# A change to a kernel

A Trainium2 kernel in raw Bass. Each change is traced through the code before it is run; then its result is given, and at the end why.

## The inputs

The reference program's inputs, by name, type and shape:

~~~text
x: float32 [16, 128, 128]
ctx_1024: float32 [16, 128, 128]
g_xattn: float32 [2]
g_ffn: float32 [2]
L0_xattn_w_q: float32 [128, 128]
L0_xattn_b_q: float32 [128]
L0_xattn_w_k: float32 [128, 128]
L0_xattn_b_k: float32 [128]
L0_xattn_w_v: float32 [128, 128]
L0_xattn_b_v: float32 [128]
L0_xattn_w_o: float32 [128, 128]
L0_xattn_b_o: float32 [128]
L0_ffn_gate_w: float32 [128, 64]
L0_ffn_shared_gate_w: float32 [128, 1]
L0_ffn_shared_gate_up_w: float32 [128, 512]
L0_ffn_shared_down_w: float32 [256, 128]
L0_ffn_expert_gate_up_w: float32 [64, 128, 128]
L0_ffn_expert_down_w: float32 [64, 64, 128]
L1_xattn_Wq: float32 [128, 128]
L1_xattn_bq: float32 [128]
L1_xattn_Wk: float32 [128, 128]
L1_xattn_bk: float32 [128]
L1_xattn_Wv: float32 [128, 128]
L1_xattn_bv: float32 [128]
L1_xattn_Wo: float32 [128, 128]
L1_xattn_bo: float32 [128]
L1_ffn_W: float32 [128, 128]
L1_ffn_b: float32 [128]
L1_ffn_V_r: float32 [128, 32]
L1_ffn_C: float32 [128, 32]
~~~

## The kernel

This version passes the check below. Parts that the changes do not touch are left out, as marked.

~~~python
from contextlib import ExitStack
import numpy as np
import concourse.bass as bass
from concourse import mybir
F32 = mybir.dt.float32
F16 = mybir.dt.float16
BF16 = mybir.dt.bfloat16
I32 = mybir.dt.int32
I16 = mybir.dt.int16
ALU = mybir.AluOpType
ACT = mybir.ActivationFunctionType
AXX = mybir.AxisListType.X
P = 128
NB = 16
D = 128
T = NB * P
HEADS, DH = 16, 8
G = 4
J = 4
SCALE = float(DH) ** -0.5
EXPERTS, TOPK, CAP = 64, 8, 64
FE = 64
FS = 256
SLOTS = EXPERTS * CAP
EG = 16
NG = EXPERTS // EG
DIG = 8
# ... lines 28 to 34 stand in the diff
    c = np.zeros((P, NCONST), np.float32)
    p = np.arange(P)
    c[:, C_ID:C_ID + P] = np.eye(P)
    c[:, C_TRI:C_TRI + P] = p[:, None] < p[None, :]
    for j in range(J):
        c[:, C_QUAD + j] = p // 32 == j
    c[:, C_OWN:C_OWN + EG] = p[:, None] % EG == np.arange(EG)[None, :]
    c[:, C_DIG:C_DIG + DIG] = np.arange(DIG)
    c[:, C_TOK:C_TOK + NB] = p[:, None] + P * np.arange(NB)[None, :] + 1
    c[:, C_TOK8:C_TOK8 + NB] = TOPK * (p[:, None] + P * np.arange(NB)[None, :]) - TOPK * np.arange(NB)[None, :] - 1
    return c
def program(nc, x, ctx, consts, wqkvo, bcol, brow, gates, gate_w, sgu, sdown, egu, edown,
            ffn_wt, ffn_vt, ffn_ct, out):
    with ExitStack() as es:
        def sb(name, shape, dt=F32):
            return es.enter_context(nc.sbuf_tensor(name, shape, dt))
        def sem(name):
            return es.enter_context(nc.semaphore(name))
        bank = [es.enter_context(nc.psum_tensor(f"bank{i}", [P, 512], F32)) for i in range(8)]
# ... lines 54 to 59 left out
        NBO = 3 * D
        BIG = sb("BIG", [P, 8192])
        BR = BIG[:, 0:NBO]
        BR_rest = BIG[:, NBO:2 * NBO]
        BR_part = BIG[:, 2 * NBO:3 * NBO].bitcast(BF16).rearrange("p (k n) -> p k n", k=2)
        B3 = sb("B3", [P, NBO], BF16)
        GT = sb("GT", [P, 4])
        TH = sb("TH", [P, 4])
        ones_b = sb("ones_b", [P, P], BF16)
# ... lines 69 to 77 left out
        HL = sb("HL", [P, 2, 2, P], F16)
        SEL = sb("SEL", [P, 2, 2, G, P], F16)
        QS = sb("QS", [P, 512], F16)
        STORE_A = sb("STORE_A", [P, 2048])
        STORE_B = sb("STORE_B", [P, 2048])
        QM = STORE_A[:, :].bitcast(F16).rearrange("p (b g j q) -> p b g j q", b=2, g=G, j=J)
        KS = sb("KS", [P, 2, G, P], F16)
        VM = sb("VM", [P, 2, G, D])
        VM_p = VM[:, :, :, :].rearrange("p b g d -> p b (g d)")
        VM_blocks = [bass.AP(v.tensor, v.offset, [v.ap[0], [32, J], [D + DH, G], [1, DH]]) for v in (VM_p[:, 0, :], VM_p[:, 1, :])]
        NM = sb("NM", [P, G, J], BF16)
        E = STORE_B[:, :].rearrange("p (g n) -> p g n", g=G)
        RD = sb("RD", [P, D])
        CN = sb("CN", [P, 2, D])
        STATS = sb("STATS", [P, 2, 6])
        MV = sb("MV", [P, NB, 2])
        MV_now = sb("MV_now", [P, 2])
# ... lines 95 to 101 stand in the diff
        SGU = sb("SGU", [P, 2 * FS])
        SD = sb("SD", [P, 2, D])
        EGU = sb("EGU", [P, EXPERTS, 2 * FE])
        ED = sb("ED", [P, EXPERTS // 2, D])
        ROUTE = sb("ROUTE", [P, 4, NB, EXPERTS])
        LG = ROUTE[:, 0, :, :]
        LM = sb("LM", [P, NB, EXPERTS])
        MASK = sb("MASK", [P, NB, EXPERTS], BF16)
        POS = ROUTE[:, 1, :, :]
        COUNT = ROUTE[:, 2, :, :]
        SLOT3 = ROUTE[:, 3, :, :].rearrange("p n e -> p (n e)").bitcast(I16).rearrange("p (w n e) -> p w n e", w=2, n=NB)
        SLOT, HI = SLOT3[:, 0, :, :], SLOT3[:, 1, :, :]
        LOW = sb("LOW", [P, NB, EXPERTS], I16)
        TOP = sb("TOP", [P, NB, 8])
        SUMS = sb("SUMS", [P, NB])
        SG = sb("SG", [P, NB])
        HOT = BIG[:, :].bitcast(F16).rearrange("p (w n g s e) -> p w n g s e", w=2, n=NB, g=NG, s=DIG)
# ... lines 119 to 121 left out
        IDI = sb("IDI", [P, CH], I32)
        OWNP = sb("OWNP", [P, DIG, 2, EG])
        WD = sb("WD", [P, CH, 2])
        DST = sb("DST", [P, CH], I32)
        XG = STORE_A[:, :].rearrange("p (b s n) -> p b s n", b=2, s=DIG)
        TG = sb("TG", [P, 512])
        H1 = sb("H1", [P, 512])
        AH = sb("AH", [P, EG // 2, 2, CAP])
        YT = sb("YT", [P, DIG, DIG, EG // 2, 2])
        YS = ROUTE[:, :, :, :].rearrange("p a n e -> p (a n e)").rearrange("p (c d) -> p c d", d=D)
        TS_ = STORE_B[:, 0:1024].rearrange("p (c n) -> p c n", c=2)
        HS = STORE_B[:, 1024:2048].rearrange("p (c n) -> p c n", c=2)
        SH = sb("SH", [P, 4, D])
        PART = YS[:, 0:2 * TOPK, :].rearrange("p (b k) d -> p b (k d)", b=2)
        HALF = H1[:, :]
        QUARTER = TG[:, 0:256]
        YSUM = sb("YSUM", [P, 2, D])
        STATS_T = sb("STATS_T", [P, 2, 6])
        MV_T = sb("MV_T", [P, 2, 2])
# ... lines 141 to 146 stand in the diff
        WF = sb("WF", [P, D])
        FWT = sb("FWT", [P, D])
        FVC = sb("FVC", [32, 2, D])
        zrow = sb("zrow", [1, ROW])
        OT = EGU[:, 0:8, :].rearrange("p (b n) d -> p b n d", b=2)
        ld_con, ld_w, ld_b, ld_moe, ld_ffn = (sem(n) for n in ("ld_con", "ld_w", "ld_b", "ld_moe", "ld_ffn"))
        ld_shared = sem("ld_shared")
        ld_x = [sem(f"ld_x{m}") for m in range(4)]
        ld_w0, sel_zero, vm_zero, sel_set = sem("ld_w0"), sem("sel_zero"), sem("vm_zero"), sem("sel_set")
        cx_in = [sem("cx_in0"), sem("cx_in1")]
        const_set, dve_set, bias_mm, bias_set = sem("const_set"), sem("dve_set"), sem("bias_mm"), sem("bias_set")
        gates_done = sem("gates_done")
        max_mm, max_got, score_mm, exp_done, pv_mm = (sem(n) for n in ("max_mm", "max_got", "score_mm", "exp_done", "pv_mm"))
        xn_done, tr_mm, xc_done = sem("xn_done"), sem("tr_mm"), sem("xc_done")
        qk_mm, hi_done, split_done = sem("qk_mm"), sem("hi_done"), sem("split_done")
        qs_mm, q_stacked = sem("qs_mm"), sem("q_stacked")
        q_masked, q_masked3 = sem("q_masked"), sem("q_masked3")
        ks_mm, k_stacked = sem("ks_mm"), sem("k_stacked")
# ... lines 165 to 171 stand in the diff
            sem(n) for n in ("m_lg", "m_lgc", "m_top", "m_exp", "m_step", "m_mask", "m_less", "m_inv"))
        m_scan, m_w, m_dest, m_raw, m_slot = sem("m_scan"), sem("m_w"), sem("m_dest"), sem("m_raw"), sem("m_slot")
        m_pos, m_hot, m_ids, m_idx = sem("m_pos"), sem("m_hot"), sem("m_ids"), sem("m_idx")
        m_tab, m_tabw = sem("m_tab"), sem("m_tabw")
        g_in = [sem(f"g_in{g}") for g in range(NG)]
        g_tr, g_xt, g_up, g_tanh, g_h1, g_act, g_dn, g_yt, g_bk, g_ys, g_wd, g_own = (
            sem(n) for n in ("g_tr", "g_xt", "g_up", "g_tanh", "g_h1", "g_act", "g_dn", "g_yt", "g_bk", "g_ys", "g_wd", "g_own"))
        y_st = sem("y_st")
        h_mm, h_tanh, h_h1, h_act, h_dn, h_sh, h_x = (sem(n) for n in ("h_mm", "h_tanh", "h_h1", "h_act", "h_dn", "h_sh", "h_x"))
        p_in = [sem("p_in0"), sem("p_in1")]
        p_first, p_step, p_sum, p_x, p_stat, p_aggr, p_var, p_rs = (
            sem(n) for n in ("p_first", "p_step", "p_sum", "p_x", "p_stat", "p_aggr", "p_var", "p_rs"))
        f_mm, f_x = sem("f_mm"), sem("f_x")
        f_st = [sem("f_st0"), sem("f_st1")]
        x_v = x.rearrange("(n p) d -> p n d", p=P)
        ctx_v = ctx.rearrange("(n p) d -> n p d", p=P)
        out_v = out.rearrange("(m n p) d -> m p n d", p=P, n=4)
# ... lines 189 to 192 left out
        def wait(eng, semaphore, value):
            if isinstance(value, int) and value <= 0:
                return
            eng.wait_ge(semaphore, value)
        def over_batches(eng, layer, step, peeled=1):
# ... lines 198 to 207 left out
        def _(sp):
# ... lines 209 to 243 left out
            def parts_tile(i, p, n):
                if isinstance(n, int):
                    wait(sp, p_first, n - 1)
                else:
                    wait(sp, p_step, 2 * n - 7)
                sp.dma_start(PART[:, p, :], parts_v[i * 2 + p, :, :]).then_inc(p_in[p], 16)
            for p in range(2):
                parts_tile(0, p, p)
            for p in range(2):
                parts_tile(1, p, 2 + p)
                ctx_tile(1, p, NB + 2 + p, False)
            with sp.Fori(2, NB // 2) as i:
                for p in range(2):
                    parts_tile(i, p, i * 2 + p)
                    ctx_tile(i, p, i * 2 + (NB + p), False)
            for m in range(4):
                sp.wait_ge(f_x, m + 1)
                sp.dma_start(out_v[m], OT[:, m % 2, :, :]).then_inc(f_st[m % 2], 16)
            for s in f_st:
# ... lines 263 to 287 stand in the diff
                               ALU.add).then_inc(m_dest, 1)
            pool.wait_ge(m_exp, 4)
            pool.wait_ge(m_inv, 1)
            pool.tensor_tensor(TB[:, :, D:D + EXPERTS], LM[:, :, :],
                               SUMS[:, :].rearrange("p (n o) -> p n o", o=1).to_broadcast([P, NB, EXPERTS]),
                               ALU.mult).then_inc(m_w, 1)
            pool.wait_ge(zero_st, 16 * (NB + 1))
            pool.wait_ge(m_tabw, 32)
            for g in range(NG):
                pool.wait_ge(m_idx, 1)
                for s in range(DIG):
                    c = g * DIG + s
                    pool.indirect_dma_start(GA[:, c, :], None, table[:, :],
                                            bass.IndirectOffsetOnAxis(ap=IDI[:, c:c + 1], axis=0)).then_inc(g_in[g], 16)
            for g in range(NG):
                pool.wait_ge(g_wd, g + 1)
# ... lines 304 to 309 left out
            def tile_sum(i, p, n):
                pool.wait_ge(p_in[p], i * 16 + 16)
                wait(pool, p_sum, n - 2)
                pool.tensor_tensor(HALF[:, :], PART[:, p, 0:512], PART[:, p, 512:1024], ALU.add).then_inc(p_step, 1)
                pool.wait_ge(p_step, n * 2 - 3)
                pool.tensor_tensor(QUARTER[:, :], HALF[:, 0:256], HALF[:, 256:512], ALU.add).then_inc(p_step, 1)
                pool.wait_ge(p_step, n * 2 - 2)
                wait(pool, p_x, n - 1)
                pool.tensor_tensor(YSUM[:, p, :], QUARTER[:, 0:128], QUARTER[:, 128:256], ALU.add).then_inc(p_sum, 1)
            def tile_rsqrt(p, n):
                pool.wait_ge(p_var, n + 1)
                wait(pool, xn_done, n + (NB - 1))
                pool.tensor_tensor(RS_T[:, p, :], VAR_T[:, p, :], minus_half[:, 0:1], ALU.pow).then_inc(p_rs, 1)
            for p in range(2):
                tile_rsqrt(p, p)
                tile_sum(1, p, 2 + p)
            with pool.Fori(2, NB // 2) as i:
                for p in range(2):
                    tile_rsqrt(p, i * 2 + (p - 2))
# ... lines 329 to 336 stand in the diff
                pe.wait_ge(ld_w, 16)
                pe.wait_ge(ld_ffn, 48)
                for layer in range(2):
                    pe.matmul(bank[6][:, layer * D:(layer + 1) * D], BC[:, layer, 2:3].to_broadcast([P, P]),
                              W[:, layer, 3, :], start=True, stop=True)
                pe.matmul(bank[6][:, 2 * D:3 * D], FVC[:, 0, :], FVC[:, 1, :], start=True, stop=True).then_inc(bias_mm, 1)
            def transposes(layer, i, p, B, o=7):
                wait(pe, xn_done, B + 1)
                pe.wait_ge(cx_in[p], i * 16 + (NB // 2 * layer + 1) * 16)
                if o == 7:
                    wait(pe, split_done, B)
                    wait(pe, x_done, B - 3)
                pe.transpose(bank[o][:, 0:D], XN[:, p, :], ident)
                pe.transpose(bank[o][:, D:2 * D], CXB[:, p, :], ident).then_inc(tr_mm, 1)
            def v_project(layer, p, B, o=7):
                pe.matmul(bank[o][:, 0:D], XC[:, p, D:2 * D], W[:, layer, 2, :], start=True, stop=True).then_inc(v_mm, 1)
# ... lines 353 to 403 left out
            def o_project(layer, p, B, read, value):
# ... lines 405 to 408 left out
                pe.matmul(bank[7][:, 0:D], ones_b[:, :], B3[:, off:off + D], start=False, stop=True).then_inc(o_mm, 1)
# ... lines 410 to 423 left out
            def last_products(m):
                pe.wait_ge(e_xt, 4 + m + 1)
                for n in range(4):
# ... lines 427 to 429 left out
                    mm = pe.matmul(bank[m][:, n * P:(n + 1) * P], ones_b[:, :], B3[:, 2 * D:NBO],
# ... lines 431 to 433 left out
            def attention(layer):
# ... lines 435 to 445 left out
                    pe.wait_ge(sel_set, 1)
                q_stack(B0)
                pe.wait_ge(xc_done, B0 + 2)
                stack(1, ks_mm, 5)
                pe.wait_ge(v_done, B0 + 1)
                qk_project(layer, 1, B0 + 1, 6)
                if layer == 0:
                    pe.wait_ge(const_set, 9)
                pe.wait_ge(q_stacked, B0 + 1)
                q_stack(B0 + 1)
                max_pass(0, 0, B0)
                max_pass(0, 1, B0)
                scores(0, 0, B0)
                def step(i, p, B, last):
                    q = 1 - p
                    end = last and p == 1
# ... lines 462 to 468 stand in the diff
                            max_pass(q, g - 2, B + 1)
                        if g < 3:
# ... lines 471 to 476 stand in the diff
                            elif p == 0:
                                o_project(layer, q, B - 1, v_done, B + 2)
                            else:
                                o_project(layer, q, B - 1, x_done, B - 1)
                        if g > 0:
                            weighted(p, g - 1, B)
                        elif not first:
                            weighted(q, G - 1, B - 1)
                        if g == 0 and not end:
                            k_stack(B + 1)
                        if g == 0 and not last:
                            transposes(layer, i + 1, p, B + 2)
                        if g == 1 and not last:
                            qk_project(layer, p, B + 2)
                        if g == 1 and not end:
                            if last:
# ... lines 493 to 526 left out
            for t in range(7):
                pe.matmul(bank[6][:, (t + 1) * 64:512], ones_b[:, :], MASK[:, t:t + 1, :].to_broadcast([P, 7 - t, 64]),
# ... lines 529 to 532 left out
            for t in range(8):
                pe.matmul(bank[7][:, :], ones_b[:, :], MASK[:, t:t + 1, :].to_broadcast([P, 8, 64]),
# ... lines 535 to 547 left out
            for t in range(8, 15):
                pe.matmul(bank[7][:, (t - 7) * 64:512], ones_b[:, :], MASK[:, t:t + 1, :].to_broadcast([P, 15 - t, 64]),
# ... lines 550 to 555 left out
            def expert_in(g):
                pe.wait_ge(g_in[g], 16 * DIG)
                for h in range(2):
                    if g == 1:
                        pe.wait_ge(g_xt, h + 1)
                    elif g > 1:
# ... lines 562 to 622 left out
            expert_back(3)
            pe.wait_ge(g_yt, NG)
            shared_up(2, 0)
            pe.wait_ge(h_sh, 2)
            shared_up(2, 1)
            pe.wait_ge(h_act, 5)
            shared_down(2)
            shared_up(3, 0)
            pe.wait_ge(h_sh, 3)
            shared_up(3, 1)
            shared_down(3)
            pe.wait_ge(g_xt, 2 * NG)
            pe.wait_ge(g_ys, 2 * NG)
            attention(1)
            transposed_tiles(1, 3)
            last_products(3)
        @block.scalar
# ... lines 640 to 653 stand in the diff
                act.activation(XC[:, p, :], bank[o][:, 0:2 * D], ACT.Copy).then_inc(xc_done, 1)
            def values(p, B, o=7):
                wait(act, v_mm, B + 1)
                wait(act, pv_mm, B * 4 - 4)
                act.activation(VM_blocks[p], bank[o][:, 0:D].rearrange("p (j g d) -> p j g d", j=J, g=G),
                               ACT.Copy).then_inc(v_done, 1)
            def high_parts(layer, B, o=7):
                wait(act, qk_mm, B + 1)
                wait(act, ks_mm, B)
                act.activation(HL[:, 0, 0, :], bank[o][:, D:2 * D], ACT.Identity, bias=BC[:, layer, 0:1])
                act.activation(HL[:, 1, 0, :], bank[o][:, 2 * D:3 * D], ACT.Identity,
                               bias=BC[:, layer, 1:2]).then_inc(hi_done, 1)
            def q_stack_out(B):
                wait(act, qs_mm, B + 1)
                wait(act, q_masked, B)
                wait(act, q_masked3, B)
                act.activation(QS[:, :], bank[4][:, :], ACT.Copy).then_inc(q_stacked, 1)
# ... lines 671 to 686 left out
                act.activation(XNT[:, m * 512:(m + 1) * 512], bank[4][:, :], ACT.Copy).then_inc(e_xt, 1)
            def logits(m):
                act.wait_ge(zero_st, 16 * (NB + 1))
                act.wait_ge(m_lg, m + 1)
                v = bank[m][:, 0:260].rearrange("p (n e) -> p n e", n=4)
                act.activation(SG[:, 4 * m:4 * m + 4], v[:, :, EXPERTS], ACT.Copy)
                act.activation(LG[:, 4 * m:4 * m + 4, :], v[:, :, 0:EXPERTS], ACT.Copy).then_inc(m_lgc, 1)
            def attention(layer):
                B0 = NB * layer
                transposed(0, B0)
                if layer == 0:
                    act.wait_ge(vm_zero, 1)
                    act.wait_ge(ld_w0, 32)
                high_parts(layer, B0)
                values(0, B0, 6)
                transposed(1, B0 + 1, 5)
                q_stack_out(B0)
# ... lines 704 to 709 stand in the diff
                    q = 1 - p
                    for g in range(G):
                        if g == 0 and not end:
                            q_stack_out(B + 1)
                        if g == 1 and not end:
                            q_mask3(q, B + 1)
                        if g < 3:
                            exponentials(g + 1, B)
                        elif not end:
                            exponentials(0, B + 1)
                        if g == 0 and not end:
                            k_stack_out(q, B + 1)
                        if g == 0 and not last:
                            transposed(p, B + 2)
                        if g == 1 and not end:
                            values(q, B + 1)
# ... lines 726 to 733 left out
            def logit_exponentials(m):
                act.wait_ge(m_top, m + 1)
                for t in range(4 * m, 4 * m + 4):
                    ins = act.activation(LM[:, t, :], LG[:, t, :], ACT.Exp, bias=NTOP[:, t:t + 1])
                ins.then_inc(m_exp, 1)
# ... lines 739 to 744 left out
            act.activation(SG[:, :], SG[:, :], ACT.Tanh, scale=0.5).then_inc(m_less, 1)
# ... lines 746 to 754 left out
            def shared_tanh(m, c):
                act.wait_ge(h_mm, 4 * m + 2 * c + 1)
                wait(act, h_h1, 2 * (m - 1) + c + 1)
                act.activation(TS_[:, c, :], bank[4 * c][:, :], ACT.Tanh, scale=0.5).then_inc(h_tanh, 1)
# ... lines 759 to 764 left out
            def expert_tanh(g):
                act.wait_ge(g_up, g + 1)
                wait(act, g_h1, g)
                act.activation(TG[:, :], bank[2][:, :], ACT.Tanh, scale=0.5).then_inc(g_tanh, 1)
            def expert_out(g):
                act.wait_ge(g_dn, g + 1)
                wait(act, g_bk, 2 * g)
                for b in range(2):
                    ins = act.activation(YT[:, :, :, :, :].rearrange("p s a k u -> p (s a) k u")[:, :, 4 * b:4 * b + 4, :],
                                         bank[b][:, :].rearrange("p (k u n) -> p n k u", k=4, u=2), ACT.Copy)
                ins.then_inc(g_yt, 1)
# ... lines 776 to 778 left out
            expert_tanh(0)
            expert_in(1)
            expert_out(0)
            expert_tanh(1)
            expert_in(2)
            expert_out(1)
            expert_tanh(2)
            expert_in(3)
            expert_out(2)
            expert_tanh(3)
            expert_out(3)
            shared_tanh(2, 0)
            shared_tanh(2, 1)
            shared_tanh(3, 0)
            shared_tanh(3, 1)
            attention(1)
# ... lines 795 to 818 stand in the diff
                if layer == 0:
                    mean, scale = MV[:, b, 0:1], RS3[:, b, :]
                else:
                    dve.wait_ge(p_rs, B + (2 - NB))
                    mean, scale = MV_T[:, p, 0:1], RS_T[:, p, :]
                dve.tensor_scalar(XN[:, p, :], X[:, b, :], mean, scale, ALU.subtract, ALU.mult).then_inc(xn_done, 1)
            def tile_add(i, p, n):
                wait(dve, p_sum, n - 1)
                b = i * 2 + p
                dve.scalar_tensor_tensor(out=X[:, b, :], in0=YSUM[:, p, :], scalar=1.0, in1=X[:, b, :],
                                         op0=ALU.mult, op1=ALU.add).then_inc(p_x, 1)
            def before_tile_statistics(n):
                dve.wait_ge(p_x, n + 1)
                wait(dve, p_aggr, n - 1)
            def tile_statistics(i, p, n):
                dve.bn_stats(STATS_T[:, p, :], X[:, i * 2 + p, :]).then_inc(p_stat, 1)
            def before_tile_variance(n):
                dve.wait_ge(p_stat, n + 1)
                wait(dve, xn_done, n + (NB - 1))
            def tile_variance(p, n):
                dve.bn_aggr(MV_T[:, p, :], STATS_T[:, p, :]).then_inc(p_aggr, 1)
            def tile_variance_out(p, n):
                dve.wait_ge(p_aggr, n + 1)
                wait(dve, p_rs, n)
                dve.tensor_scalar(VAR_T[:, p, :], MV_T[:, p, 1:2], EPS, None, ALU.add).then_inc(p_var, 1)
            def input_statistics(lo, hi):
                for n in range(lo, hi + 1):
                    if n < hi:
                        if n >= 2:
                            dve.wait_ge(mv_done, n - 1)
                        dve.bn_stats(STATS[:, n % 2, :], X[:, n, :]).then_inc(stat_done, 1)
                    if n > lo:
                        dve.wait_ge(stat_done, n)
                        dve.bn_aggr(MV[:, n - 1, :], STATS[:, (n - 1) % 2, :]).then_inc(mv_done, 1)
# ... lines 853 to 859 stand in the diff
            dve.tensor_scalar(negid_b[:, :], ident, -1.0, None, ALU.mult).then_inc(dve_set, 1)
            dve.tensor_copy(tri_b[:, :], CON[:, C_TRI:C_TRI + P])
            dve.tensor_scalar(off_b[:, :], ident, -float(CAP), None, ALU.mult)
            dve.tensor_copy(DIGS[:, :, :, :], CON[:, C_DIG:C_DIG + DIG].rearrange("p (g s o) -> p g s o", g=1, o=1)
                            .to_broadcast([P, NG, DIG, EG])).then_inc(dve_set, 1)
            dve.wait_ge(sel_zero, 1)
            rows = ident.rearrange("p (j g d) -> p g j d", j=J, g=G)
            for part in range(2):
                for t in range(2):
                    for which, term in ((0, 2 * t + part), (1, 2 * part + t)):
                        out_rows = SEL[:, which, part, :, :].rearrange("p g (j t d) -> p g j t d", j=J, t=4)
                        ins = dve.tensor_copy(out_rows[:, :, :, term, :], rows)
            ins.then_inc(sel_set, 1)
            def output_biases():
                dve.wait_ge(bias_mm, 1)
# ... lines 875 to 886 stand in the diff
                dve.wait_ge(const_set, 9)
                dve.tensor_copy(B3[0:1, 0:NBO], BR_part[0:1, 0, :])
                dve.tensor_copy(B3[32:33, 0:NBO], BR_part[32:33, 1, :])
                dve.tensor_copy(B3[64:65, 0:NBO], BR[64:65, :]).then_inc(bias_set, 1)
            def maxima(g, B):
                wait(dve, max_mm, B * 4 + (g + 1))
                wait(dve, score_mm, B * 4 + (g - 3))
                dve.tensor_reduce(NM[:, g, :], bank[g % 2][:, :].rearrange("p (j k) -> p j k", j=J), AXX,
                                  ALU.max).then_inc(max_got, 1)
            def low_parts(layer, B, o=7):
                wait(dve, hi_done, B + 1)
                for which in range(2):
                    ins = dve.scalar_tensor_tensor(out=HL[:, which, 1, :], in0=bank[o][:, (1 + which) * D:(2 + which) * D],
                                                   scalar=BC[:, layer, which:which + 1], in1=HL[:, which, 0, :],
                                                   op0=ALU.add, op1=ALU.subtract)
                ins.then_inc(split_done, 1)
            def q_mask(p, B):
                wait(dve, q_stacked, B + 1)
                wait(dve, score_mm, B * 4 - 4)
                for j in range(J - 1):
                    ins = dve.tensor_scalar(QM[:, p, :, j, :], QS[:, :].rearrange("p (g q) -> p g q", g=G),
                                            CON[:, C_QUAD + j:C_QUAD + j + 1], None, ALU.mult)
                ins.then_inc(q_masked, 1)
# ... lines 910 to 913 left out
            def normalise_context(p, B):
                wait(dve, recip_done, B + 1)
                dve.tensor_tensor(CN[:, p, :], bank[5 + p][:, 0:D], RD[:, :], ALU.mult).then_inc(ctx_done, 1)
            def residual(layer, i, p, B):
                wait(dve, o_mm, B + 1)
                b = i * 2 + p
                dve.scalar_tensor_tensor(out=X[:, b, :], in0=bank[7][:, 0:D], scalar=TH[:, layer:layer + 1],
                                         in1=X[:, b, :], op0=ALU.mult, op1=ALU.add).then_inc(x_done, 1)
            def before_statistics(layer, B):
                wait(dve, x_done, B + 1)
                wait(dve, mv_done, B + (NB - 1))
            def before_mean_variance(layer, B):
                wait(dve, stat_done, B + (NB + 1))
                wait(dve, mv_done, B + NB)
            def statistics(layer, i, p, B):
                dve.bn_stats(STATS[:, p, :], X[:, i * 2 + p, :]).then_inc(stat_done, 1)
            def mean_variance(layer, i, p, B):
                dve.bn_aggr(MV_now[:, :], STATS[:, p, :]).then_inc(aggr_done, 1)
            def keep_mean_variance(layer, i, p, B):
                wait(dve, aggr_done, B + 1)
                dve.tensor_copy(MV[:, i * 2 + p, :], MV_now[:, :]).then_inc(mv_done, 1)
            routing_steps = [0]
            def link(ins):
# ... lines 937 to 947 stand in the diff
                ins.then_inc(e_xn, 1)
            def best(m):
                c = slice(4 * m, 4 * m + 4)
                dve.wait_ge(m_lgc, m + 1)
                for t in range(4 * m, 4 * m + 4):
                    ins = dve.max(TOP[:, t, :], LG[:, t, :])
                link(ins)
                for t in range(4 * m, 4 * m + 4):
                    ins = dve.match_replace(POS[:, t, :], TOP[:, t, :], LG[:, t, :], -3.0e38)
                dve.tensor_scalar(NTOP[:, c], TOP[:, c, 0], -1.0, None, ALU.mult).then_inc(m_top, 1)
                dve.wait_ge(m_top, m + 1)
                dve.tensor_tensor(MASK[:, c, :], POS[:, c, :], LG[:, c, :], ALU.not_equal).then_inc(m_mask, 1)
            def last_out(m):
                dve.wait_ge(f_mm, m + 1)
                if m >= 2:
                    dve.wait_ge(f_st[m % 2], 16)
                dve.scalar_tensor_tensor(out=OT[:, m % 2, :, :].rearrange("p n d -> p (n d)"), in0=bank[m][:, :],
                                         scalar=TH[:, 3:4], in1=X[:, 4 * m:4 * m + 4, :].rearrange("p n d -> p (n d)"),
                                         op0=ALU.mult, op1=ALU.add).then_inc(f_x, 1)
            next_work = (best, last_out)
            def attention(layer):
                B0 = NB * layer
                def first_sum(n):
                    dve.wait_ge(p_in[n], 16)
                    dve.tensor_reduce(YSUM[:, n, :], PART[:, n, :].rearrange("p (k d) -> p d k", k=TOPK), AXX,
                                      ALU.add).then_inc(p_first, 1)
# ... lines 974 to 996 left out
                def step(i, p, B, last):
                    q = 1 - p
                    end = last and p == 1
                    first = isinstance(i, int) and i == 0
                    one_back = i - 1 if p == 0 else i
                    alone = first and p == 0
                    arriving = layer == 1 and not last and not (isinstance(i, int) and B + 3 >= 2 * NB)
                    ni, n = i + 1 + p, B + (3 - NB)
                    for g in range(G):
# ... lines 1006 to 1011 left out
                        elif not end:
# ... lines 1013 to 1027 left out
                            if not first:
                                mean_variance(layer, i - 1, p, B - 2)
                                keep_mean_variance(layer, i - 1, p, B - 2)
                            if not alone:
                                normalise_context(q, B - 1)
                        if g == 2:
                            if not last:
                                low_parts(layer, B + 2)
                            if arriving:
                                tile_add(ni, q, n)
                        if g == 3:
                            if arriving:
                                tile_statistics(ni, q, n)
                                before_tile_variance(n)
                            if not alone:
                                residual(layer, one_back, q, B - 1)
                            if arriving:
# ... lines 1045 to 1051 stand in the diff
                            next_tiles(layer, 2)
                        if end and g == 3:
                            next_work[layer](0)
                        if layer == 0 and alone:
                            if g < 3:
                                dve.wait_ge(ld_x[g + 1], 16)
                                input_statistics(4 * g + 4, 4 * g + 8)
                            else:
                                output_biases()
# ... lines 1061 to 1069 stand in the diff
                reciprocals(1, B1)
                normalise_context(1, B1)
                for p in range(2):
                    if p == 1:
                        residual(layer, n, p, B1 - 1 + p)
                    before_statistics(layer, B1 - 1 + p)
                    statistics(layer, n, p, B1 - 1 + p)
# ... lines 1077 to 1083 stand in the diff
            best(2)
            flat = "p n e -> p (n e)"
            def slots(h):
                c = slice(8 * h, 8 * h + 8)
                dve.wait_ge(m_pos, h + 1)
                dve.tensor_scalar(SLOT[:, c, :].rearrange(flat), bank[6 + h][:, :], float(CAP), None,
                                  ALU.add).then_inc(m_slot, 1)
                dve.wait_ge(m_slot, h + 1)
                dve.tensor_scalar(LOW[:, c, :], SLOT[:, c, :], DIG - 1, None, ALU.bitwise_and)
                link(dve.tensor_scalar(HI[:, c, :], SLOT[:, c, :], 3, None, ALU.logical_shift_right))
            def one_hots(t):
                for w, digit in ((0, HI), (1, LOW)):
                    of_tile = digit[:, t, :].rearrange("p (g o e) -> p g o e", g=NG, o=1)
                    ins = dve.tensor_tensor(HOT[:, w, t, :, :, :], of_tile.to_broadcast([P, NG, DIG, EG]),
                                            DIGS[:, :, :, :], ALU.is_equal)
                ins.then_inc(m_raw, 1)
            slots(0)
# ... lines 1101 to 1106 left out
            dve.tensor_tensor_scan(COUNT[:, :, :].rearrange(flat), MASK[:, :, :].rearrange(flat),
                                   MASK[:, :, :].rearrange(flat), 0.0, ALU.add, ALU.bypass).then_inc(m_scan, 1)
            dve.wait_ge(m_less, 1)
            dve.tensor_tensor(TOPX[:, :, :], TOP[:, :, :], TOP[:, :, 0:1].to_broadcast([P, NB, TOPK]),
                              ALU.subtract).then_inc(m_less, 1)
            slots(1)
            for t in range(8, NB):
                one_hots(t)
                if t == 9:
                    dve.wait_ge(m_less, 3)
                    link(dve.tensor_reduce(SUMS[:, :], TOPX[:, :, :], AXX, ALU.add))
                    link(dve.reciprocal(SUMS[:, :], SUMS[:, :]))
                    dve.tensor_scalar(SUMS[:, :], SUMS[:, :], TH[:, 2:3], 0.5, ALU.mult, ALU.mult).then_inc(m_inv, 1)
            dve.wait_ge(m_ids, 1)
            own = CON[:, C_OWN:C_OWN + EG]
            link(dve.tensor_tensor(IDX[:, :, :, :], bank[5][:, :].rearrange("p (g s e) -> p g s e", g=NG, s=DIG),
                                   own.rearrange("p (o u e) -> p o u e", o=1, u=1).to_broadcast([P, NG, DIG, EG]), ALU.mult))
            link(dve.tensor_reduce(IDF[:, :].rearrange("p (g s) -> p g s", g=NG), IDX[:, :, :, :], AXX, ALU.add))
            dve.tensor_copy(IDI[:, :], IDF[:, :]).then_inc(m_idx, 1)
            link(dve.tensor_scalar(SG[:, :], SG[:, :], 0.25, 0.25, ALU.mult, ALU.add))
            def shared_hidden(m, c):
# ... lines 1128 to 1130 left out
                dve.scalar_tensor_tensor(out=HS[:, c, :], in0=TS_[:, c, :], scalar=1.0, in1=bank[4 * c][:, :],
                                         op0=ALU.add, op1=ALU.mult).then_inc(h_h1, 1)
                dve.wait_ge(h_h1, 2 * m + c + 1)
                dve.tensor_tensor(HS[:, c, :], HS[:, c, :], bank[4 * c + 1][:, :], ALU.mult).then_inc(h_act, 1)
            def shared_out(m):
                dve.wait_ge(h_dn, m + 1)
                wait(dve, h_x, m)
                dve.tensor_tensor(SH[:, :, :], bank[4][:, :].rearrange("p (n d) -> p n d", n=4),
                                  SG[:, 4 * m:4 * m + 4].rearrange("p (n o) -> p n o", o=1).to_broadcast([P, 4, D]),
                                  ALU.mult).then_inc(h_sh, 1)
                dve.wait_ge(h_sh, m + 1)
                dve.scalar_tensor_tensor(out=X[:, 4 * m:4 * m + 4, :], in0=SH[:, :, :], scalar=TH[:, 2:3],
                                         in1=X[:, 4 * m:4 * m + 4, :], op0=ALU.mult, op1=ALU.add).then_inc(h_x, 1)
            def slot_data(g):
                dve.wait_ge(g_in[g], 16 * DIG)
                mine = GA[:, g * DIG:(g + 1) * DIG, D:ROW].rearrange("p s (w e) -> p s w e", w=2)[:, :, :, EG * g:EG * g + EG]
                link(dve.tensor_tensor(OWNP[:, :, :, :], mine,
                                       own.rearrange("p (o u e) -> p o u e", o=1, u=1).to_broadcast([P, DIG, 2, EG]), ALU.mult))
                link(dve.tensor_reduce(WD[:, g * DIG:(g + 1) * DIG, :], OWNP[:, :, :, :], AXX, ALU.add))
                dve.tensor_copy(DST[:, g * DIG:(g + 1) * DIG], WD[:, g * DIG:(g + 1) * DIG, 1]).then_inc(g_wd, 1)
            def expert_hidden(g):
                dve.wait_ge(g_tanh, g + 1)
                dve.scalar_tensor_tensor(out=H1[:, :], in0=TG[:, :], scalar=1.0, in1=bank[2][:, :],
                                         op0=ALU.add, op1=ALU.mult).then_inc(g_h1, 1)
                dve.wait_ge(g_h1, g + 1)
                wait(dve, g_dn, g)
                for u in range(2):
                    r = slice(64 * u, 64 * u + 64)
                    ins = dve.tensor_tensor(AH[r, :, u, :], H1[r, :].rearrange("p (k n) -> p k n", k=EG // 2),
                                            bank[3][r, :].rearrange("p (k n) -> p k n", k=EG // 2), ALU.mult)
                ins.then_inc(g_act, 1)
            def weighted_outputs(g):
                for h in range(2):
                    dve.wait_ge(g_bk, 2 * g + h + 1)
                    c = g * DIG + 4 * h
                    dve.tensor_tensor(YS[:, c:c + 4, :], bank[6 + h][:, :].rearrange("p (s d) -> p s d", s=4),
                                      WD[:, c:c + 4, 0:1].to_broadcast([P, 4, D]), ALU.mult).then_inc(g_ys, 1)
# ... lines 1168 to 1232 left out
~~~

## The check

Each version is built for the chip and then run in the instruction-level simulator with its race detector on. The run must end, and the outputs must be finite and agree with the reference within bounds. A version can fail by a data race, a semaphore race, a deadlock, NaN or inf, wrong values, a read of memory that it has not written, or a refusal by the build. The simulator fills memory that was never written with NaN and refuses most reads of bytes that still belong to an earlier tile. The race detector takes semaphore waits and drains, with what follows from them, as order. Queue order serves between TensorE's matmuls and transposes, except in the row-tile case below; on another engine it does not order a compute instruction's write after an earlier compute instruction's read, whatever the distance. It also counts as data races, when nothing orders them, two engines on one PSUM bank and 32-partition quadrant, reads included; two matmuls from different row tiles of one tiling mode into one bank and quadrant; and two Pool instructions in which different Q7 cores both read or both write the same 16 partitions, the cores being counted from each operand's start partition. A wait on an engine's compute instruction covers its earlier compute instructions. Most reads of SBUF or PSUM bytes last written under another tensor's name are refused, padding included.

## Change 1, to the kernel above

~~~diff
--- before.py
+++ after.py
@@ -28,7 +28,6 @@
 CH = NG * DIG
 ROW = 256
 EPS = 1e-5
-RSQRT_SEED = float(0x5F3759DF)
 C_ID, C_TRI, C_QUAD, C_OWN, C_DIG, C_TOK, C_TOK8 = 0, 128, 256, 260, 276, 284, 300
 NCONST = 316
 def shape_constants():
@@ -95,7 +94,6 @@
         RS3 = sb("RS3", [P, NB, 1])
         RS = RS3[:, :, 0]
         VE = sb("VE", [P, NB])
-        NW = sb("NW", [P, 2, NB])
         TB = sb("TB", [P, NB, ROW])
         XNT = sb("XNT", [P, T])
         GW = sb("GW", [P, EXPERTS + 1])
@@ -141,6 +139,7 @@
         VAR_T = sb("VAR_T", [P, 2, 1])
         RS_T = sb("RS_T", [P, 2, 1])
         minus_half = sb("minus_half", [P, NB])
+        FIRST = sb("FIRST", [1, 1])
         NTOP = sb("NTOP", [P, NB])
         TOPX = sb("TOPX", [P, NB, TOPK])
         ZERO = PART[:, 0, :]
@@ -165,7 +164,7 @@
         v_mm, v_done = sem("v_mm"), sem("v_done")
         recip_done, ctx_done, o_mm, x_done, stat_done, mv_done = (
             sem(n) for n in ("recip_done", "ctx_done", "o_mm", "x_done", "stat_done", "mv_done"))
-        aggr_done, rs_step = sem("aggr_done"), sem("rs_step")
+        aggr_done, funcs_set = sem("aggr_done"), sem("funcs_set")
         zero_set, zero_st = sem("zero_set"), sem("zero_st")
         e_var, e_rs, e_xn, e_tr, e_xt = (sem(n) for n in ("e_var", "e_rs", "e_xn", "e_tr", "e_xt"))
         m_lg, m_lgc, m_top, m_exp, m_step, m_mask, m_less, m_inv = (
@@ -263,25 +262,27 @@
                 sp.wait_ge(s, 32)
         @block.gpsimd
         def _(pool):
+            def rsqrt_of_variances(turn, lo, hi):
+                pool.wait_ge(e_var, turn)
+                pool.tensor_tensor(RS[:, lo:hi], VE[:, lo:hi], minus_half[:, lo:hi], ALU.pow).then_inc(e_rs, 1)
             pool.memset(ones_b[:, :], 1.0).then_inc(const_set, 1)
+            pool.memset(minus_half[:, :], -0.5).then_inc(p_rs, 1)
             pool.memset(SEL[:, :, :, :, :], 0.0).then_inc(sel_zero, 1)
             pool.memset(VM[:, :, :, :], 0.0).then_inc(vm_zero, 1)
+            rsqrt_of_variances(1, 0, 4)
             pool.memset(ones_d[:, :, :], 0.0).then_inc(const_set, 1)
             pool.wait_ge(const_set, 2)
             for g in range(G):
                 pool.memset(ones_d[:, g, g * DH:(g + 1) * DH], 1.0).then_inc(const_set, 1)
             pool.memset(B3[:, :], 0.0).then_inc(const_set, 1)
             pool.memset(zrow[:, :], float(T * TOPK)).then_inc(const_set, 1)
-            pool.memset(minus_half[:, :], -0.5).then_inc(p_rs, 1)
             pool.memset(AH[:, :, :, :], 0.0).then_inc(const_set, 1)
             pool.memset(ZERO, 0.0).then_inc(zero_set, 1)
             pool.wait_ge(const_set, 9)
             pool.memset(zrow[:, 0:D + EXPERTS], 0.0).then_inc(zero_set, 1)
-            def rsqrt_of_variances(turn, lo, hi):
-                pool.wait_ge(e_var, turn)
-                pool.tensor_tensor(RS[:, lo:hi], VE[:, lo:hi], minus_half[:, lo:hi], ALU.pow).then_inc(e_rs, 1)
-            rsqrt_of_variances(1, 0, 12)
-            rsqrt_of_variances(2, 12, NB)
+            rsqrt_of_variances(2, 4, NB)
+            rsqrt_of_variances(3, 0, 12)
+            rsqrt_of_variances(4, 12, NB)
             pool.wait_ge(m_scan, 1)
             pool.tensor_tensor(TB[:, :, D + EXPERTS:ROW], COUNT[:, :, :],
                                CON[:, C_TOK8:C_TOK8 + NB].rearrange("p (n o) -> p n o", o=1).to_broadcast([P, NB, EXPERTS]),
@@ -329,8 +330,8 @@
                     tile_sum(i, p, i * 2 + p)
             for p in range(2):
                 tile_rsqrt(p, NB - 2 + p)
-            rsqrt_of_variances(3, 0, 12)
-            rsqrt_of_variances(4, 12, NB)
+            rsqrt_of_variances(5, 0, 12)
+            rsqrt_of_variances(6, 12, NB)
         @block.tensor
         def _(pe):
             def output_biases():
@@ -462,7 +463,7 @@
                     first = isinstance(i, int) and i == 0 and p == 0
                     for g in range(G):
                         if layer == 0 and isinstance(i, int) and B == 1 and g == 1:
-                            pe.wait_ge(bias_set, 3)
+                            pe.wait_ge(bias_set, 2)
                         if g < 2:
                             max_pass(p, g + 2, B)
                         elif not end:
@@ -471,6 +472,8 @@
                             scores(p, g + 1, B)
                         elif not end:
                             scores(q, 0, B + 1)
+                        if g == 3 and layer == 0 and isinstance(i, int) and B == 1:
+                            pe.wait_ge(bias_set, 3)
                         if g == 3 and not first:
                             if not last:
                                 o_project(layer, q, B - 1, split_done, B + 3)
@@ -640,14 +643,14 @@
         def _(act):
             act.dma_start(W[:, 0, :, :], wqkvo[:, 0, :, :]).then_inc(ld_w0, 16)
             act.dma_start(BC[:, :, :], bcol).then_inc(ld_w0, 16)
+            act.wait_ge(const_set, 1)
+            act.activation(FIRST[:, :], ones_b[0:1, 0:1], ACT.Tanh)
             act.dma_start(W[:, 1, :, :], wqkvo[:, 1, :, :]).then_inc(ld_w, 16)
             act.dma_start(GT[:, :], gates.rearrange("(a n) -> a n", a=1).to_broadcast([P, 4])).then_inc(ld_b, 16)
             act.dma_start(BR[:, :], brow.rearrange("(a n) -> a n", a=1).to_broadcast([P, NBO])).then_inc(ld_b, 16)
             act.dma_start(FWT[:, :], ffn_wt).then_inc(ld_ffn, 16)
             act.dma_start(FVC[:, 0, :], ffn_vt).then_inc(ld_ffn, 16)
             act.dma_start(FVC[:, 1, :], ffn_ct).then_inc(ld_ffn, 16)
-            act.wait_ge(ld_b, 32)
-            act.activation(TH[:, :], GT[:, :], ACT.Tanh).then_inc(gates_done, 1)
             def transposed(p, B, o=7):
                 wait(act, tr_mm, B + 1)
                 wait(act, v_mm, B - 1)
@@ -704,6 +707,9 @@
                 k_stack_out(0, B0, 5)
                 q_mask3(0, B0)
                 high_parts(layer, B0 + 1, 6)
+                if layer == 0:
+                    act.wait_ge(ld_b, 32)
+                    act.activation(TH[:, :], GT[:, :], ACT.Tanh).then_inc(gates_done, 1)
                 exponentials(0, B0)
                 def step(i, p, B, last):
                     end = last and p == 1
@@ -795,24 +801,8 @@
             transposed_tiles(1, 3)
         @block.vector
         def _(dve):
-            steps_taken = [0]
-            def link(ins):
-                steps_taken[0] += 1
-                ins.then_inc(rs_step, 1)
-                dve.wait_ge(rs_step, steps_taken[0])
-            def rsqrt_seed(c):
-                link(dve.tensor_scalar(VE[:, c], MV[:, c, 1], EPS, None, ALU.add))
-                link(dve.tensor_scalar(RS[:, c].bitcast(I32), VE[:, c].bitcast(I32), -0.5, RSQRT_SEED, ALU.mult, ALU.add))
-            def newton_step(c):
-                link(dve.tensor_tensor(NW[:, 0, c], RS[:, c], RS[:, c], ALU.mult))
-                link(dve.scalar_tensor_tensor(out=NW[:, 1, c], in0=NW[:, 0, c], scalar=-0.5, in1=VE[:, c],
-                                              op0=ALU.mult, op1=ALU.mult))
-                link(dve.scalar_tensor_tensor(out=RS[:, c], in0=NW[:, 1, c], scalar=1.5, in1=RS[:, c],
-                                              op0=ALU.add, op1=ALU.mult))
-            def rsqrt_of_variances(lo, hi):
-                rsqrt_seed(slice(lo, hi))
-                for n in range(3):
-                    newton_step(slice(lo, hi))
+            def variances(lo, hi):
+                dve.tensor_scalar(VE[:, lo:hi], MV[:, lo:hi, 1], EPS, None, ALU.add).then_inc(e_var, 1)
             def normalised(layer, i, p, B):
                 wait(dve, tr_mm, B - 1)
                 b = i * 2 + p
@@ -853,7 +843,8 @@
             dve.wait_ge(ld_x[0], 16)
             input_statistics(0, 4)
             dve.wait_ge(mv_done, 4)
-            rsqrt_of_variances(0, 4)
+            variances(0, 4)
+            dve.wait_ge(e_rs, 1)
             for p in range(2):
                 normalised(0, 0, p, p)
             dve.wait_ge(ld_con, 16)
@@ -875,12 +866,17 @@
                 dve.wait_ge(ld_b, 32)
                 dve.tensor_tensor(WF[:, :], bank[6][:, 2 * D:3 * D], FWT[:, :], ALU.add).then_inc(bias_set, 1)
                 dve.tensor_tensor(BR[:, 0:2 * D], bank[6][:, 0:2 * D], BR[:, 0:2 * D], ALU.add).then_inc(bias_set, 1)
-                dve.wait_ge(bias_set, 2)
-                dve.tensor_copy(BR_part[:, 0, :], BR[:, :]).then_inc(dve_set, 1)
-                dve.wait_ge(dve_set, 3)
-                dve.tensor_tensor(BR_rest[:, :], BR[:, :], BR_part[:, 0, :], ALU.subtract).then_inc(dve_set, 1)
-                dve.wait_ge(dve_set, 4)
-                dve.tensor_copy(BR_part[:, 1, :], BR_rest[:, :]).then_inc(dve_set, 1)
+            def bias_parts(g):
+                if g == 1:
+                    dve.wait_ge(bias_set, 2)
+                    dve.tensor_copy(BR_part[:, 0, :], BR[:, :]).then_inc(dve_set, 1)
+                    dve.wait_ge(dve_set, 3)
+                    dve.tensor_tensor(BR_rest[:, :], BR[:, :], BR_part[:, 0, :], ALU.subtract).then_inc(dve_set, 1)
+                    dve.wait_ge(dve_set, 4)
+                    dve.tensor_copy(BR_part[:, 1, :], BR_rest[:, :]).then_inc(dve_set, 1)
+                    return
+                if g == 3:
+                    return
                 dve.wait_ge(dve_set, 5)
                 dve.tensor_tensor(BR[:, :], BR_rest[:, :], BR_part[:, 1, :], ALU.subtract).then_inc(dve_set, 1)
                 dve.wait_ge(dve_set, 6)
@@ -937,11 +933,8 @@
                 routing_steps[0] += 1
                 ins.then_inc(m_step, 1)
                 dve.wait_ge(m_step, routing_steps[0])
-            def variances(layer, lo, hi):
-                dve.wait_ge(mv_done, NB * (layer + 1) + hi)
-                dve.tensor_scalar(VE[:, lo:hi], MV[:, lo:hi, 1], EPS, None, ALU.add).then_inc(e_var, 1)
             def next_tiles(layer, m):
-                dve.wait_ge(e_rs, 2 * layer + m // 3 + 1)
+                dve.wait_ge(e_rs, 2 * layer + m // 3 + 3)
                 for t in range(4 * m, 4 * m + 4):
                     ins = dve.tensor_scalar(TB[:, t, 0:D], X[:, t, :], MV[:, t, 0:1], RS[:, t:t + 1],
                                             ALU.subtract, ALU.mult)
@@ -1045,7 +1038,8 @@
                                 tile_variance(q, n)
                                 tile_variance_out(q, n)
                         if last and p == 0 and g == 0:
-                            variances(layer, 0, 12)
+                            dve.wait_ge(mv_done, NB * (layer + 1) + 12)
+                            variances(0, 12)
                         if last and p == 0 and g >= 2:
                             next_tiles(layer, g - 2)
                         if end and g == 0:
@@ -1061,9 +1055,11 @@
                         elif layer == 0 and first:
                             if g == 0:
                                 dve.wait_ge(mv_done, NB)
-                                rsqrt_seed(slice(4, NB))
+                                variances(4, NB)
                             else:
-                                newton_step(slice(4, NB))
+                                bias_parts(g)
+                            if g == 3:
+                                dve.wait_ge(e_rs, 2)
                 over_batches(dve, layer, step, peeled=layer + 1)
                 n = NB // 2 - 1
                 B1 = B0 + NB - 1
@@ -1077,7 +1073,8 @@
                     before_mean_variance(layer, B1 - 1 + p)
                     mean_variance(layer, n, p, B1 - 1 + p)
                     keep_mean_variance(layer, n, p, B1 - 1 + p)
-                variances(layer, 12, NB)
+                dve.wait_ge(mv_done, NB * (layer + 2))
+                variances(12, NB)
                 next_work[layer](1)
                 next_tiles(layer, 3)
             attention(0)
~~~

### Trace

1. The hunks, in order.
 - `RSQRT_SEED` and `NW` go. `FIRST` [1,1] F32 arrives. `rs_step` becomes `funcs_set`.
 - Pool: `rsqrt_of_variances` is defined first. The `minus_half` memset moves up to second place. Turn 1 (0..4) follows the `VM` memset; turns 2 (4..16), 3 and 4 follow the `zrow` memset. The tail turns become 5 and 6.
 - PE: at B == 1 the `bias_set` wait drops to 2 at g == 1, with a wait for 3 at g == 3.
 - ACT: `const_set >= 1` and a Tanh into `FIRST`. The `TH` Tanh moves into `attention(0)`, before `exponentials(0, B0)`.
 - DVE: the Newton code goes. `variances(lo, hi)` writes `VE` and increments `e_var`. The bias splitting moves from `output_biases` into `bias_parts(g)`. The `e_rs` thresholds shift by 2 and the `mv_done` waits move to the callers.

2. Removed names. `link` (the `rs_step` one), `rsqrt_seed` and `newton_step` are replaced at each printed call. The later `link` counts `m_step` through `routing_steps` and is a separate definition inside DVE's `attention`-level code. `funcs_set` has no printed use, so nothing waits on it. SBUF shrinks: `NW` held 2 * 16 * 4 = 128 bytes per partition, more than the one-element `FIRST` even when padded.

3. `e_var` and `e_rs` counts.
 - DVE increments `e_var` at `variances(0, 4)` (1), at `variances(4, NB)` in step B = 1, g = 0 (2), at B = 14, g = 0 (3), and after the last tiles (4). Layer 1 adds 5 and 6.
 - Pool calls turns 1 to 6 with matching ranges: 0..4, 4..16, 0..12, 12..16, 0..12, 12..16.
 - `next_tiles` waits `2 * layer + m // 3 + 3`: 3, 3, 3, 4 in layer 0, and 5, 5, 5, 6 in layer 1.
 - Each threshold names the turn that wrote its columns. Each semaphore has one incrementing engine, so no other increment meets a wait.

4. `VE` and `RS` hazards.
 - `variances(4, NB)` writes columns that turn 1 does not read. `variances(0, 12)` rewrites `VE[:, 0:12]`; DVE has passed `dve.wait_ge(e_rs, 2)` at B = 1, g = 3, which covers both Pool reads. `variances(12, NB)` is covered by the same wait.
 - In layer 1, DVE has waited `e_rs >= 4` in `next_tiles(0, 3)`.
 - Turn 3 overwrites `RS[:, 0:12]`, which DVE read in `normalised`. Pool waits `e_var >= 3`, a later DVE instruction than those reads, and a wait covers the earlier ones. Turn 4 has the same form through `e_var >= 4`.
 - The Pool write over its own earlier `RS` is ordered through `e_rs`, then DVE, then `e_var`.

5. When is `RS` first read? Tiles 0 and 1 follow `dve.wait_ge(e_rs, 1)`. Tiles 2 and 3 lie in turn 1's range. The removed third `newton_step` on columns 4..15 ended at B = 1, g = 3, and the new wait `e_rs >= 2` stands at that same point, so no correct reader of column 4 or above stood earlier. `MV[:, 4:16, 1]` is read after `mv_done >= NB`. `MV[:, 0:4, 1]` is read after `mv_done >= 4`.

6. Could Pool stall someone? Turn 1 needs only `e_var` 1. DVE reaches that from `ld_x[0]` and its own statistics, before `sel_zero` or `const_set 9`. Turn 2 stands after all nine `const_set` increments (ones_b 1, ones_d 2, four slices 6, B3 7, zrow 8, AH 9) and after both printed `zero_set` memsets. DVE's `const_set >= 9` inside `bias_parts` comes at B = 1, g = 2, by which time `e_var` 2 has been issued at g = 0. No cycle is visible.

7. Bias parts.
 - At B = 0, g = 3, `output_biases` takes `bias_set` to 2. At B = 1, g = 1, DVE waits for 2 and raises `dve_set` to 3, 4 and 5 with a wait between each producer and reader. At g = 2 it waits for 5, then 6, and copies the three `B3` rows, giving `bias_set` 3. At g = 3 it returns at once.
 - PE's wait for 2 at g = 1 covers both DVE reads of bank 6 before `weighted(1, 0, 1)`, whose context bank is `bank[5 + p]`, here bank 6.
 - PE waits for 3 before the B = 1, g = 3 `o_project`, its first use of `B3[:, off:off + D]`; B = 0 is skipped by `first`.
 - DVE's g = 2 work before the copies needs products that PE issues by g = 2, such as `qk_project` at g = 1 for `low_parts`. `residual` and its `o_mm` come only at g = 3. The loop does not close into a deadlock.

8. ACT. `FIRST` takes a bf16 element of `ones_b`, written by the Pool memset behind `const_set` 1. The output is F32 in SBUF, which is legal, and nothing reads it. The `TH` Tanh still waits `ld_b >= 32` and increments `gates_done` once. No printed line waits on `gates_done`. It now follows ACT's prologue, whose inputs come from the DVE prologue; no printed DVE line waits on it before that prologue.

9. `minus_half` is the new close access. `pool.memset(minus_half[:, :], -0.5).then_inc(p_rs, 1)` is followed by the `SEL` and `VM` memsets, `wait_ge(e_var, 1)`, and the `pow` reading columns 0..3. Does a semaphore join the memset to this read? The chain behind `e_var` 1 starts at `ld_x[0]` and no printed link touches Pool. There is no `p_rs` wait. Formerly `const_set >= 9`, carried by the later `AH` memset, covered it. So only Pool's queue order remains for this read after write.

10. Does that order suffice? The Trainium skill says a Pool core starts its share of the next instruction when its share of the current one is finished, and warns of stale bytes where a different core wrote the partitions in the preceding instruction. Here both operands start at partition 0, so every core reads partitions that it wrote itself, and two large memsets stand between. The check's explicit denial of queue order outside TensorE concerns a write after an earlier read. This is a read after a write, with distance. The passing code does place waits on adjacent Pool pairs (`HALF` to `QUARTER`), so a strict detector would report a race here. The stated rules favour order but do not prove it.

11. Other numbers. `p_rs` still has the memset as increment 1, so DVE's `p_rs >= B + (2 - NB)`, 2 at B = 16, still names `tile_rsqrt` of tile 0. The `pow` takes F32 SBUF operands of equal shape, as it already did for 0..12. The direct power replaces a three-step Newton iteration, so the values do not get worse.

12. Weighing. Counts, ranges, bank 6 and `B3` all close on printed waits. The riskiest access is turn 1's read of `minus_half`. It is closed by Pool's per-core sequence with two instructions between, not by a semaphore, and a data race there is the main alternative. The forecast is a pass with limited confidence.

Verdict before the run: it passes the check (chance of passing: 60 in 100).

### Result

The version failed with a data race.

~~~text
RaceCondition: Single-core race (core 0)
READ(minus_half) without proper synchronization with prior op WRITE(minus_half) which is Pool instruction #6, but this READ is only synchronized with Pool instructions through #4.
Prior Instruction I-237 :  PL Memset out=[dt.float32@minus_half_set:[[16, 128], [1, 16]]] mode=Const constant=3204448256  update:S[p_rs]++1
Current Instruction I-241 :  PL TensorTensor wait:S[e_var]>=1 out=[dt.float32@RS3_set:[[16, 128], [1, 4]]] in=[dt.float32@VE_set:[[16, 128], [1, 4]], dt.float32@minus_half_set:[[16, 128], [1, 4]]] op=AluOpType.pow  update:S[e_rs]++1
  Fil
~~~

## Trying a fix

Steps 9 and 10 located this access: Pool's `pow` (I-241) reads `minus_half` behind only `e_var` >= 1, while memset I-237, Pool #6, increments `p_rs`; synchronisation reaches #4. Queue order did not suffice. Turn 1 needs `p_rs` >= 1; later turns follow `const_set` 9.

~~~diff
--- before.py
+++ after.py
@@ -270,4 +270,5 @@
             pool.memset(SEL[:, :, :, :, :], 0.0).then_inc(sel_zero, 1)
             pool.memset(VM[:, :, :, :], 0.0).then_inc(vm_zero, 1)
+            pool.wait_ge(p_rs, 1)
             rsqrt_of_variances(1, 0, 4)
             pool.memset(ones_d[:, :, :], 0.0).then_inc(const_set, 1)
~~~

The memset's own increment makes `p_rs` 1, so the wait covers the write before `pow` reads it and cannot deadlock: the memset stands earlier on Pool. Later `p_rs` increments come from `tile_rsqrt`, after the wait, so the count is safe. No memory is added. The remaining risk is a second fault behind this one, such as the early `const_set` 1 wait; a pass is likelier. Chance of passing: 80 in 100.

The patched version passed the check.

The run confirms that the added wait on `p_rs` gives the detector the missing order; the patched version was not run on a chip. It cures the fault: the memset's own increment releases turn 1. The early turn, the merged `pow` path and the split bias work all stay. Turn 1 now also waits for that memset to complete.

## Why change 1 failed

The check's text and the message decide it: semaphore waits and drains make order, queue order is granted between TensorE's matmuls and transposes, except in the row-tile case, and the message shows that it did not serve on Pool. Before the change, `pool.wait_ge(const_set, 9)` protected the read: its last increment, on the `AH` memset, came after the `minus_half` memset. Harm on a chip is not run and unclear: each core reads its own partitions here, with two memsets between.

The trace in hindsight. Step 9 found the exact pair and noted correctly that only queue order remained. Step 10 then went wrong. It kept only "a write after an earlier read" from the check and concluded that the stated rules "favour order" for a read after a write, helped by distance. The clause before it, in the same sentence, grants queue order between TensorE's matmuls and transposes, except in the row-tile case, and the sentence before names only semaphore waits and drains, with what follows from them, as order.

The printed code pointed the same way: `pool.wait_ge(p_step, n * 2 - 3)` stands between the write of `HALF` and its read on the same engine. Step 10 quoted that pair, called a race the result of "a strict detector", and set it aside. Step 12 repeated the error by calling the access closed "by Pool's per-core sequence", which is an argument about the chip and does not answer the detector.

The counts in steps 3, 7 and 11 stand on recount: `e_var` turns 1 to 6, `dve_set` and `bias_set`, and `p_rs` equal to 2 at B = 16. The patched version leaves all of them unchanged.

To carry over. When an instruction on an engine other than TensorE is moved ahead of a wait that used to cover an earlier write on that engine which it reads, look for a semaphore wait or a drain, or an order that follows from them, that covers that write; under this check the engine's queue order does not stand in for one, and here two memsets between did not help.
